# A change to a kernel

A Trainium2 kernel in raw Bass. Each change is traced through the code before it is run; then its result is given, and at the end why.

## The inputs

From the reference program:

~~~python
kernel_name = 'mk_early_fusion_d1_tok_img2048_r4_0b6e7c'
~~~

The reference program's inputs, by name, type and shape:

~~~text
x: float32 [8, 256, 64, 2]
txt: float32 [8, 128, 512]
L0_tok_log_dt: float32 [256]
L0_tok_B_ri: float32 [256, 64, 2]
L0_tok_inv_A_real: float32 [256, 64]
L0_tok_A_imag: float32 [256, 64]
L0_attn_Wq: float32 [512, 512]
L0_attn_Wk: float32 [128, 512]
L0_attn_Wv: float32 [128, 512]
L0_attn_Wo: float32 [512, 512]
L0_ffn_gate_w: float32 [64, 512]
L0_ffn_w_gate: float32 [64, 512, 352]
L0_ffn_w_up: float32 [64, 512, 352]
L0_ffn_w_down: float32 [64, 352, 512]
L0_ffn_sw_gate: float32 [512, 704]
L0_ffn_sw_up: float32 [512, 704]
L0_ffn_sw_down: float32 [704, 512]
~~~

## The kernel

This version passes the check below. Parts that the changes do not touch are left out, as marked.

~~~python
from contextlib import ExitStack
import numpy as np
import concourse.bass as bass
from concourse import mybir
F32 = mybir.dt.float32
F32R = mybir.dt.float32r
BF16 = mybir.dt.bfloat16
U32 = mybir.dt.uint32
ALU = mybir.AluOpType
ACT = mybir.ActivationFunctionType
AX = mybir.AxisListType
P = 128
# ... lines 13 to 29 left out
        self.KC, self.NT, self.SEQ, self.D, self.IS = D // P, SEQ // P, SEQ, D, IS
# ... lines 31 to 63 left out
class Late:
    def __init__(self, arena, KC, D, E, SEQ, CAP, I):
# ... lines 66 to 71 left out
        self.rows = part(arena, n, [3, D + E])
# ... lines 73 to 75 left out
        self.after = n
# ... lines 77 to 81 left out
def load_gate_up(sp, place, w_gate, w_up, p, done):
    for e in range(2):
        for g, w in enumerate((w_gate, w_up)):
            sp.dma_start(place[:, e, g], w[2 * p + e].rearrange("(p k) i -> p k i", p=P)).then_inc(done, 16)
def load_down(sp, place, w_down, p, done):
    I = w_down.shape[1]
    full = I // P
    for e in range(2):
        sp.dma_start(place[:, e, 0:full, :], w_down[2 * p + e][0:full * P, :].rearrange("(c p) d -> p c d", p=P))\
            .then_inc(done, 16)
        sp.dma_start(place[0:I - full * P, e, full, :], w_down[2 * p + e][full * P:I, :]).then_inc(done, 16)
def state_space_phase(nc, x, log_dt, B_ri, inv_A_real, A_imag, ident_in, h_dram, bulk, arena, late,
# ... lines 94 to 101 left out
    with ExitStack() as ctx:
# ... lines 103 to 106 left out
        def sem(name):
            return ctx.enter_context(nc.semaphore(name))
# ... lines 109 to 137 left out
        D = Wq.shape[1]
# ... lines 139 to 141 left out
        NW = len(weights)
        NX = NW - Wo.shape[0] // P
        rows = bulk[:, 0:NW * D].rearrange("p (n d) -> p n d", n=NW)
# ... lines 145 to 164 left out
        q_ready = sem("ss_q_ready")
# ... lines 166 to 182 left out
        def _(sp):
# ... lines 184 to 193 left out
            for n, (wm, o) in enumerate(weights):
                sp.dma_start(rows[:, n], wm[o * P:(o + 1) * P, :]).then_inc(w_loaded, 16)
# ... lines 196 to 210 left out
        def _(act):
# ... lines 212 to 215 left out
            nc.scalar.activation(minus_one, ident, ACT.Copy, scale=-1.0).then_inc(minus_ready, 1)
            def weights_low(n):
                act.wait_ge(w_left, n + 1)
                nc.scalar.activation(halves(n)[1], turned_bank(2), ACT.Copy).then_inc(w_lo_done, 1)
            for n in range(NW):
                act.wait_ge(w_turned, n + 1)
                nc.scalar.activation(halves(n)[0], turned_bank(n % 2), ACT.Copy).then_inc(w_hi_done, 1)
# ... lines 223 to 225 left out
            nc.scalar.activation(gwT[:], psK[:, NW % 2, 0:KC * NE].rearrange("p (k e) -> p k e", k=KC), ACT.Copy)\
# ... lines 227 to 230 left out
            nc.scalar.activation(minus_zi, Za[:, 1], ACT.Copy, scale=-1.0).then_inc(minus_zi_ready, 1)
# ... lines 232 to 236 left out
            def last_squares(q):
                hs = slice(q * QCH, (q + 1) * QCH)
# ... lines 239 to 243 left out
            for k in range(NCHUNK):
# ... lines 245 to 247 left out
                for s in range(2 if k < NCHUNK - 1 else 1):
                    nc.scalar.activation(out[:, k % 2, s].rearrange("p h b -> p (h b)"), result_bank(k, s), ACT.Copy)\
                        .then_inc(evacuated[s], 1)
                if k % 2 == 1 and k // 2 + 2 < HALF // QCH:
                    act.wait_ge(q_ready, k // 2 + 1)
                    last_squares(k // 2 + 2)
        @block.vector
        def _(dve):
# ... lines 256 to 330 left out
            def products(hs, old, new, z, count):
                nh = hs.stop - hs.start
                t = [bt[:, j * 2048:j * 2048 + nh * count].rearrange("p (h a) -> p h a", a=count) for j in range(2)]
                zb = [a[:, hs].rearrange("p (h a) -> p h a", a=1).to_broadcast([P, nh, count]) for a in z]
# ... lines 335 to 349 left out
            every = slice(0, HALF)
            for i in range(1, 4):
                n = 2 ** i
                m = link(sums(*products(every, slice(0, n), slice(n, 2 * n), power[i], n)))
            dve.sem_inc(q_half, 1)
            n = STEP // 4
            odd = products(every, slice(1, n, 2), slice(n + 1, 2 * n, 2), power[4], n // 2)
# ... lines 357 to 361 left out
            def basis(q):
                hs = slice(q * QCH, (q + 1) * QCH)
                n = STEP // 2
                wait(dve, q_ready, q)
                odd = products(hs, slice(1, n, 2), slice(n + 1, 2 * n, 2), power[5], n // 2)
                dve.wait_ge(q_squared, q + 2)
                even_powers(squares32[:, q % 2], hs, n)
                sums(*odd).then_inc(q_ready, 1)
            dve.wait_ge(w_turned, NW + 1)
            for k in range(NCHUNK):
                hs = slice(k * CHUNK, (k + 1) * CHUNK)
# ... lines 373 to 389 left out
        def _(pe):
# ... lines 391 to 403 left out
            def weights_left(n):
                pe.wait_ge(w_hi_done, n + 1)
                wait(pe, w_lo_done, n)
                for k in range(KC):
                    ks = slice(k * P, (k + 1) * P)
                    T.matmul(psK[:, 2, ks], rows[:, n, ks], ident, start=True, stop=False)
                    m = T.matmul(psK[:, 2, ks], minus_one, halves(n)[0][:, k, :], start=False, stop=True)
                m.then_inc(w_left, 1)
            for n in range(NW + 1):
                wait(pe, w_hi_done, n - 1)
                for k in range(KC):
                    ks = slice(k * P, (k + 1) * P)
                    if n < NW:
                        m = T.transpose(psK[:, n % 2, ks], rows[:, n, ks], ident)
# ... lines 418 to 424 left out
            for k in range(NCHUNK):
                pe.wait_ge(q_ready, k // 2 + 1)
# ... lines 427 to 430 left out
                for i in range(HPB):
                    for t in range(4):
                        for s in range(2):
                            half = slice(64 * s, 64 * s + 64)
# ... lines 435 to 440 left out
def shape_constants(B, SEQ, E, CAP):
    HD = 32
    NT = SEQ // P
    inv = (np.float32(1.0) / np.float32(10000.0) ** (np.arange(0, HD, 2, dtype=np.float32) / np.float32(HD))).astype(np.float32)
    f = np.arange(SEQ, dtype=np.float32)[:, None] * inv[None]
    emb = np.concatenate([f, f], axis=-1)
    sign = np.where(np.arange(HD) < HD // 2, -1.0, 1.0).astype(np.float32)
    tiles = lambda a: np.ascontiguousarray(a.reshape(NT, P, HD).transpose(1, 0, 2))
# ... lines 449 to 468 left out
def attention_phase(nc, h_dram, txt, tabs, WxT, WoT, gwT, acc, xrow, x2T_dram, slot_table, consts, bulk,
# ... lines 470 to 472 left out
    D = NA * STEP
    SEQ = S0 + txt.shape[1]
    NT = SEQ // P
    KC = D // P
    NH, NKV, HD = 16, 4, 32
    REP = NH // NKV
    NTILE = REP + 1
    E, TOPK, CAP = 64, 6, 64
    SPLIT = 3 * HD
    QR = SPLIT + 1
    NSLOT = E * CAP
    RING = 2 * REP
    EPS = 1e-5
    with ExitStack() as ctx:
        def sb(name, shape, dt=F32):
            return ctx.enter_context(nc.sbuf_tensor(name, shape, dt))
        def sem(name):
            return ctx.enter_context(nc.semaphore("at_" + name))
        ident = late.ident
        ones = sb("at_ones", [P, HD])
        upper = sb("at_upper", [P, 2, P], BF16)
        cos = sb("at_cos", [P, NT, HD])[:]
        sin = sb("at_sin", [P, NT, HD])[:]
# ... lines 496 to 510 left out
        r1 = part(arena, 10752, [NT, NTILE, P])
        r2 = part(arena, 12672, [2, NTILE, P])
        qhi = part(arena, 13952, [NTILE, SEQ], F32R)
        qlo = part(arena, 15872, [NTILE, SEQ], F32R)
        qb = part(late.arena, 7168, [REP, SEQ], BF16)
        kb = part(late.arena, 7936, [NKV, SEQ], BF16)
        vv = part(arena, 27008, [3, NT, NKV * HD])
        QT = part(arena, 17792, [NH + NKV, SEQ], F32R)[0:QR]
        maxes = sb("at_maxes", [P, 2, NT, HD])[:]
        mrow = sb("at_mrow", [P, 2, NT, HD])[:]
        PT = bulk[:].rearrange("p (r t q) -> p r t q", r=RING, t=NT)
        sT = part(arena, 28160, [SEQ])
        rcol = sb("at_rcol", [P, SEQ // HD])
        oT = part(arena, 25472, [NKV, SEQ])
        x2_rows = part(late.arena, 8704, [NT, D + E])
        x2_last = bulk[:, 7488:7488 + NT * (D + E)].rearrange("p (s d) -> p s d", s=NT)
        def x2_of(d):
            return x2_last if d == B - 1 else x2_rows
        x2T = sb("at_x2T", [P, KC, SEQ])
        lg = sb("at_lg", [P, NT, E])
        mx = sb("at_mx", [P, NT, 8])
        mi = sb("at_mi", [P, NT, 8], U32)
        mf = sb("at_mf", [P, NT, 8])
        nm = sb("at_nm", [P, NT])
        es = part(late.arena, late.after, [NT, E])
        ssum = sb("at_ssum", [P, NT])
        rsum = sb("at_rsum", [P, NT])
        iota = sb("at_iota", [P, E])
        slot0 = sb("at_slot0", [P, E])
        hot = sb("at_hot", [P, NT * TOPK, E], BF16)
        mask = sb("at_mask", [P, NT, E], BF16)
        base = sb("at_base", [P, E])
        pos = es
        over = lg[:]
        start = nc.sbuf_base
        hv = sb("at_hv", [P, NT * TOPK, E])
        threes = nc.alloc_sbuf_tensor_at("at_threes", [P, NT, TOPK // 2, E], BF16, offset=start)[:]
        sf = sb("at_sf", [P, NT * TOPK])
        si = sb("at_si", [P, 2, NT * TOPK], U32)
        tokf = sb("at_tokf", [P, NT])
        toki = sb("at_toki", [P, 2, NT], U32)
        upf = PT[:, 0, 0, 0:2 * P].rearrange("p (a t) -> p a t", a=2)
        ps = ctx.enter_context(nc.psum_tensor("at_ps", [P, 8, 512], F32))
        ident_ok = sem("ident_ok")
        consts_in, consts_ok, ones_ok, table_set = sem("consts_in"), sem("consts_ok"), sem("ones_ok"), sem("table_set")
        a_in, var_ready, rstd_ready, xn_ready = sem("a_in"), sem("var_ready"), sem("rstd_ready"), sem("xn_ready")
        x_turned, xhi_ready, xlo_ready = sem("x_turned"), sem("xhi_ready"), sem("xlo_ready")
        q_ready, kv_ready, rope_q, rope_k = sem("q_ready"), sem("kv_ready"), sem("rope_q"), sem("rope_k")
# ... lines 559 to 564 stand in the diff
        sums_done, pv_done = sem("sums_done"), sem("pv_done")
        divide_step, o_ready, ohi_ready, olo_ready = sem("divide_step"), sem("o_ready"), sem("ohi_ready"), sem("olo_ready")
        r_in, proj_done, h2_ready = sem("r_in"), sem("proj_done"), sem("h2_ready")
        var2_ready, rstd2_ready, x2_ready = sem("var2_ready"), sem("rstd2_ready"), sem("x2_ready")
        x2_turned, x2T_ready, logits_ready, lg_copied = sem("x2_turned"), sem("x2T_ready"), sem("logits_ready"), sem("lg_copied")
        gmax_ready, gexp_ready, mask_ready = sem("gmax_ready"), sem("gexp_ready"), sem("mask_ready")
        pos_ready, pos_read, place_ready = sem("pos_ready"), sem("pos_read"), sem("place_ready")
        slot_rows_ready, score_rows, slots_ready = sem("slot_rows_ready"), sem("score_rows"), sem("slots_ready")
        h2_stored, x2_stored, x2T_stored, scattered = sem("h2_stored"), sem("x2_stored"), sem("x2T_stored"), [sem(f"scattered{i}") for i in range(2)]
        stats_step, row_step, route_step = sem("stats_step"), sem("row_step"), sem("route_step")
        rstd_step, rstd_step2, slot_step = sem("rstd_step"), sem("rstd_step2"), sem("slot_step")
        w_staged = [sem(f"w_staged{i}") for i in range(3)]
        w_hi, w_lo = sem("w_hi"), sem("w_lo")
        pads_in, table_in, carried = sem("pads_in"), sem("table_in"), sem("carried")
        x2_in, x2hi_ready, x2lo_ready = sem("x2_in"), sem("x2hi_ready"), sem("x2lo_ready")
        s_gate_done, s_up_done, s_down_done = sem("s_gate_done"), sem("s_up_done"), sem("s_down_done")
        s_silu_done, s_mult_done = sem("s_silu_done"), sem("s_mult_done")
        s_hi_done, s_lo_done, so_ready = sem("s_hi_done"), sem("s_lo_done"), sem("so_ready")
        block = ctx.enter_context(nc.Block())
        SC, SW = shared.SC, shared.SW
        w_gate, w_up, w_down, sw_gate, sw_up, sw_down = experts
        pair_gu, pair_d = pair_places(bulk, KC, w_gate.shape[2], (w_gate.shape[2] + P - 1) // P, D)
        def piece(n):
            if n < 2 * KC:
                g, k = n // KC, n % KC
                return shared.gu_raw[:, 1, g, k, :], shared.gu[:, 0, g, k, :], shared.gu[:, 1, g, k, :]
            c = n - 2 * KC
            return shared.d_raw[0:SW[c], 1, c, :], shared.d[0:SW[c], 0, c, :], shared.d[0:SW[c], 1, c, :]
        PIECES = 2 * KC + SC
        PIECE_SLOT = {5 + n: (n,) for n in range(8)}
        def gate_bank(i, c):
            return (5, 3)[(i + c) % 2]
        def out_bank(s):
# ... lines 598 to 600 left out
        UNITS = NH * NT
        HALF_UNITS = UNITS // 2
# ... lines 603 to 621 left out
        STACK = 16 * (2 * 6 + P // HD)
        def unit(u):
            half, v = u // HALF_UNITS, u % HALF_UNITS
            return half, v // 2 % NT, v // (2 * NT), 2 * half + v % 2
        def raw_units(b, n):
            if b == 0 and n < REP:
                return 0, range(HALF_UNITS + PER_SLOT * n, HALF_UNITS + PER_SLOT * (n + 1))
            if -1 <= b < B - 1 and n >= RAW_FROM and (b >= 0 or n < RAW_FROM + REP):
                return b + 1, range(PER_SLOT * (n - RAW_FROM), PER_SLOT * (n - RAW_FROM + 1))
            return b + 1, ()
        def raw_bank(a, u):
            return (7, 4)[u % 2] if a == 0 and u >= HALF_UNITS else 5 + u % 2
        def flags(b):
            return tuple(0 <= b - k < B for k in range(-1, 4))
        ITERATIONS = range(-1, B)
        SCATTERS = NT * TOPK
        SCATTERED_LAST = 9
        @block.sync
        def _(sp):
            def rows_in(dst, b, done):
                for s in range(S0 // P):
                    sp.dma_start(dst[:, s, :].rearrange("p (a d) -> p a d", a=NA),
                                 h_dram[b, :, s * P:(s + 1) * P, :].rearrange("a p d -> p a d")).then_inc(done, 16)
                sp.dma_start(dst[:, S0 // P:NT, :], txt[b].rearrange("(s p) d -> p s d", p=P)).then_inc(done, 16)
            def stack(half):
                for g in (2 * half, 2 * half + 1):
                    rows = slice(HD * g, HD * (g + 1))
                    heads = slice(REP * g, REP * (g + 1))
                    for n, part in enumerate((qhi, qlo, qhi)):
                        sp.dma_start(QT[HD * n:HD * (n + 1), heads, :].bitcast(F32),
                                     part[rows, 0:REP, :].bitcast(F32)).then_inc(stacked[half], 16)
                    for n, part in enumerate((qhi, qhi, qlo)):
                        sp.dma_start(QT[HD * n:HD * (n + 1), NH + g, :].bitcast(F32),
                                     part[rows, REP, :].bitcast(F32)).then_inc(stacked[half], 16)
            def stack_max(half):
                heads = slice(half * NH // 2, (half + 1) * NH // 2)
                for j in range(P // HD):
# ... lines 659 to 665 stand in the diff
                    sp.dma_start(shared.gu_raw[:, 1, g], w.rearrange("(k p) i -> p k i", p=P)).then_inc(w_staged[g], 16)
                sp.wait_ge(x2T_stored, 16 * (B - 3))
                shared_rows_in(0)
            def shared_rows_in(i):
                wait(sp, s_up_done, SC * i)
                sp.dma_start(shared.x2_raw[:, 1], x2T_dram[i]).then_inc(x2_in, 16)
            def store_turned(d):
                sp.wait_ge(x2T_ready, KC * (d + 1))
                sp.dma_start(x2T_dram[d], x2T[:]).then_inc(x2T_stored, 16)
            def store_rows(d):
                sp.wait_ge(score_rows, d + 1)
                sp.dma_start(xrow[d * SEQ:(d + 1) * SEQ, :].rearrange("(s p) d -> p s d", p=P), x2_of(d))\
                    .then_inc(x2_stored, 16)
            def store_sums(c):
                sp.wait_ge(h2_ready, NT * (c + 1))
                sp.dma_start(acc[c * SEQ:(c + 1) * SEQ, :].rearrange("(s p) d -> p s d", p=P), hr[:])\
                    .then_inc(h2_stored, 16)
            rows_in(xn, 0, a_in)
            sp.dma_start(ident, ident_in).then_inc(ident_ok, 16)
            for dst, src in ((cos, cos_in), (sin, sin_in), (upf, upper_in),
                             (tokf[:], tok_in), (iota[:], slot_in[0]), (slot0[:], slot_in[1])):
                sp.dma_start(dst, src).then_inc(consts_in, 16)
            sp.wait_ge(ones_ok, 1)
            sp.dma_start(xrow[B * SEQ:B * SEQ + CAP, :], x2_rows[0:CAP, 0, :]).then_inc(pads_in, 16)
            sp.dma_start(acc[B * SEQ:B * SEQ + CAP, :], x2_rows[0:CAP, 0, 0:D]).then_inc(pads_in, 16)
            for b in ITERATIONS:
                nxt, main, prev, prev2, prev3 = flags(b)
                a, c, d, e = b + 1, b - 1, b - 2, b - 3
                if main:
                    wait(sp, scores_ready, NH * b)
                    stack(1)
                    if b > 0:
                        sp.wait_ge(mrow_ready, 2 * b + 2)
                        stack_max(1)
                if nxt and a + 1 < B:
# ... lines 701 to 714 left out
                if nxt:
                    sp.wait_ge(qhi_ready, NTILE * (a + 1))
                    sp.wait_ge(qlo_ready, NTILE * (a + 1))
                    wait(sp, scores_ready, NH * b + NH // 2)
                    stack(0)
                if nxt:
# ... lines 721 to 744 left out
            for done in scattered:
                sp.wait_ge(done, 16 * SCATTERS * B // 2)
# ... lines 747 to 751 left out
            for done in (h2_stored, x2_stored, x2T_stored):
                sp.wait_ge(done, 16 * B)
        @block.tensor
        def _(pe):
# ... lines 756 to 759 left out
                for n in steps:
                    k, (xa, wa) = n // 3, ((0, 0), (0, 1), (1, 0))[n % 3]
                    m = T.matmul(out, xs[:, xa, k, x_cols], ws[:, wa, k, w_cols], start=(n == 0),
                                 stop=(n == 3 * KC - 1))
                return m
            def scores(b, h):
                if h in (0, NH // 2):
                    pe.wait_ge(stacked[2 * h // NH], STACK * (b + 1))
                wait(pe, probs_ready, NH * b + h)
                for kt in range(NT):
                    m = T.matmul(ps[:, kt, 0:SEQ], QT[:, NH + h // REP, kt * P:(kt + 1) * P], QT[:, h, :],
                                 start=True, stop=True)
                m.then_inc(scores_ready, 1)
            def values(G, q):
                if not 0 <= G < NKV * B:
                    return
                b, g = G // NKV, G % NKV
                kt, sums = q % NT, 1 - q // NT
                if q == 0:
                    pe.wait_ge(probs_ready, REP * (G + 1))
                    wait(pe, divide_step, DIVIDE_STEPS * (G - 1) + 1 if G else 0)
                    wait(pe, max_ready, 0 if G else UNITS)
                if q == NT:
                    pe.wait_ge(v_copied, NT * (b + 1))
                    wait(pe, o_ready, G)
                for j in range(REP):
                    w = ones[:, :] if sums else vv[:, b % 3, kt, HD * g:HD * (g + 1)]
                    m = T.matmul(ps[HD * j:HD * (j + 1), 3 + sums, 0:SEQ], w, PT[:, (REP * G + j) % RING, kt, :],
                                 start=(kt == 0), stop=(kt == NT - 1))
                if q == NT - 1:
                    m.then_inc(sums_done, 1)
                if q == 2 * NT - 1:
                    m.then_inc(pv_done, 1)
# ... lines 793 to 801 stand in the diff
            def turn_x(a, k):
                if k == 0:
                    pe.wait_ge(xn_ready, NT * (a + 1))
                    wait(pe, max_ready, HALF_UNITS if a == 1 else UNITS * a)
                if k >= 2:
                    pe.wait_ge(xlo_ready, KC * a + k - 1)
                for s in range(NT):
                    m = T.transpose(ps[:, 5 + k % 2, s * P:(s + 1) * P], xn[:, s, k * P:(k + 1) * P], ident)
                m.then_inc(x_turned, 1)
            def project_q(a, s):
                pe.wait_ge(xhi_ready, KC * (a + 1))
                pe.wait_ge(xlo_ready, KC * (a + 1))
                wait(pe, rope_q, NT * a + s)
                product(ps[:, 5, 0:NH * HD], xT, slice(s * P, (s + 1) * P), WxT, slice(0, NH * HD)).then_inc(q_ready, 1)
            def project_kv(a, s):
                wait(pe, rope_k, NT * a + s)
                wait(pe, v_copied, NT * a + s)
                product(ps[:, 6, 0:2 * NKV * HD], xT, slice(s * P, (s + 1) * P), WxT,
                        slice(NH * HD, (NH + 2 * NKV) * HD)).then_inc(kv_ready, 1)
            def turn_heads(a, i):
                r = (REP, 0, 1, 2, 3)[i]
                if i == 0:
                    pe.wait_ge(rope_q, NT * (a + 1))
                    pe.wait_ge(rope_add, NT * (a + 1))
                    pe.wait_ge(v_copied, NT * (a + 1))
                if i >= 3:
                    pe.wait_ge(qlo_ready, NTILE * a + i - 2)
                if i == 2:
                    wait(pe, pos_read, a - 2)
                    wait(pe, max_ready, UNITS if a == 1 else 0)
                for s in range(NT):
                    m = T.transpose(ps[:, 5 + i % 3, s * P:(s + 1) * P], r1[:, s, r, :], ident)
                m.then_inc(heads_turned, 1)
            def project_out(c, i, bank=7):
# ... lines 836 to 845 left out
                m = product(ps[:, bank, :], oTs, slice(s * P, (s + 1) * P), WoT, slice(0, D),
# ... lines 847 to 904 left out
            for b in ITERATIONS:
                nxt, main, prev, prev2, prev3 = flags(b)
                a, c, d, e = b + 1, b - 1, b - 2, b - 3
                for n in range(NH):
                    G, steps = NKV * b + n // REP - 1, VALUE_STEPS[n % REP]
# ... lines 910 to 912 left out
                    turned = TURN_SLOT if nxt else LAST_TURN_SLOT
                    if prev2 and nxt and n == 3:
# ... lines 915 to 917 left out
                    if nxt and n == 0:
                        turn_x(a, 0)
                        turn_x(a, 1)
                    if nxt and n == 7:
# ... lines 922 to 926 left out
                    if prev2 and n == (4 if nxt else 5):
                        logits(d)
                    if prev2 and n == (6 if nxt else 7):
# ... lines 930 to 932 left out
                    if nxt and prev and n in OUT_FIRST:
# ... lines 934 to 936 left out
                    if nxt and n == 0:
# ... lines 938 to 941 left out
                    if nxt and n in KV_SLOT:
                        project_kv(a, KV_SLOT[n])
                    if prev2 and n in turned and (n == 2 or not nxt):
                        turn_x2(d, turned[n][0])
                    if nxt and n in Q_SLOT:
                        project_q(a, Q_SLOT[n])
                    if nxt and n == 7:
# ... lines 949 to 954 left out
                    if nxt and prev and n in OUT_SECOND:
# ... lines 956 to 963 left out
                project_out(B - 1, i, 0)
            logits(B - 2)
            for i in range(4, 12):
                project_out(B - 1, i, i // 4)
            shared_unit(0)
            places(B - 2)
            shared_unit(1)
            shared_unit(2)
            turn_x2(B - 1, 0, (0, 1))
            turn_x2(B - 1, 1, (0, 1))
            shared_unit(3)
            turn_x2(B - 1, 2, (0, 1))
            turn_x2(B - 1, 3, (0, 1))
            shared_unit(4)
            logits(B - 1, 0)
            for u in range(5, 9):
                shared_unit(u)
            places(B - 1)
            for u in range(9, SHARED_UNITS * EARLY):
                shared_unit(u)
        @block.scalar
        def _(act):
            A = nc.scalar
            act.wait_ge(ones_ok, 1)
            def normalised(a, s):
                act.wait_ge(rstd_ready, a + 1)
                A.activation(xn[:, s, :], xn[:, s, :], ACT.Identity, bias=shift[:, s:s + 1],
                             scale=rstd[:, s:s + 1]).then_inc(xn_ready, 1)
            def exponentials(b, n):
                N = NH * b + n
                if N >= RING:
                    act.wait_ge(pv_done, N // REP - 1)
                act.wait_ge(scores_ready, N + 1)
# ... lines 997 to 1011 stand in the diff
                A.activation(x2T[:, k, :], ps[:, bank, 0:SEQ], ACT.Copy).then_inc(x2T_ready, 1)
            def logits_copied(d, bank=7):
                act.wait_ge(logits_ready, d + 1)
                wait(act, mask_ready, d)
                wait(act, slot_rows_ready, d)
                A.activation(lg[:], ps[:, bank, 0:NT * E].rearrange("p (s e) -> p s e", s=NT), ACT.Copy)\
                    .then_inc(lg_copied, 1)
            def gate_exponentials(d):
                act.wait_ge(gmax_ready, d + 1)
                wait(act, score_rows, d)
                for s in range(NT):
                    A.activation(es[:, s, :], lg[:, s, :], ACT.Exp, bias=nm[:, s:s + 1],
                                 accum_out=ssum[:, s:s + 1]).then_inc(gexp_ready, 1)
            def normalised2(d):
                act.wait_ge(rstd2_ready, d + 1)
                if d == B - 1:
                    act.wait_ge(pv_done, NKV * B)
                else:
                    act.wait_ge(pads_in, 32)
                    wait(act, x2_stored, 16 * d)
                for s in range(NT):
                    A.activation(x2_of(d)[:, s, 0:D], hr[:, s, :], ACT.Identity, bias=shift2[:, s:s + 1],
                                 scale=rstd2[:, s:s + 1]).then_inc(x2_ready, 1)
            def shared_rows_hi(i):
                act.wait_ge(x2_in, 16 * (i + 1))
                A.activation(shared.x2[:, 0], shared.x2_raw[:, 1], ACT.Copy).then_inc(x2hi_ready, 1)
            def silu_shared(i, c):
                n = SC * i + c
                act.wait_ge(s_gate_done, n + 1)
                wait(act, s_mult_done, n)
                A.activation(shared.sil[0:SW[c], :], ps[0:SW[c], gate_bank(i, c), 0:SEQ], ACT.Silu)\
                    .then_inc(s_silu_done, 1)
            def hi_shared(i, c):
                act.wait_ge(s_mult_done, SC * i + c + 1)
                if c == 0:
                    wait(act, s_down_done, NT * i)
                A.activation(shared.h[0:SW[c], 0, c, :], shared.sh[0:SW[c], c % 2, :], ACT.Copy).then_inc(s_hi_done, 1)
            def out_hi(G):
                act.wait_ge(o_ready, G + 1)
                wait(act, proj_done, NT * (G // NKV))
                A.activation(oTs[:, 0, G % NKV, :], oT[:, G % NKV, :], ACT.Copy).then_inc(ohi_ready, 1)
            def weights_hi(m):
                raw, hi, lo = piece(m)
                act.wait_ge(w_staged[min(m // KC, 2)], 16 * SC if m >= 2 * KC else 16)
                A.activation(hi, raw, ACT.Copy).then_inc(w_hi, 1)
            for s in range(NT):
                normalised(0, s)
            act.wait_ge(consts_in, 16 * 6)
            A.activation(upper[:], upf, ACT.Copy).then_inc(consts_ok, 1)
            for b in ITERATIONS:
                nxt, main, prev, prev2, prev3 = flags(b)
                a, c, d, e = b + 1, b - 1, b - 2, b - 3
                for n in range(NH):
                    if main:
                        exponentials(b, n)
                    if nxt and n - 1 in KV_SLOT:
                        s = KV_SLOT[n - 1]
                        act.wait_ge(kv_ready, NT * a + s + 1)
                        act.wait_ge(rope_k, NT * a + s + 1)
                        if s == 0:
                            wait(act, pv_done, NKV * (a - 2))
                        A.activation(vv[:, a % 3, s, :], ps[:, 6, P:2 * P], ACT.Copy).then_inc(v_copied, 1)
                    if nxt and n in BF16_SLOT:
                        bf16_heads(a, BF16_SLOT[n])
                    if nxt and n == 0:
                        for k in range(KC):
                            act.wait_ge(x_turned, KC * a + k + 1)
                            A.activation(xT[:, 0, k, :], ps[:, 5 + k % 2, 0:SEQ], ACT.Copy).then_inc(xhi_ready, 1)
                    if prev2 and n == (4 if nxt else 5):
                        logits_copied(d)
                    for k in (TURN_SLOT if nxt else LAST_TURN_SLOT).get(n, ()) if prev2 else ():
                        x2_copied(d, k)
                    for k in DIVIDED.get(n, ()):
                        if 0 <= NKV * b + k < NKV * B:
                            out_hi(NKV * b + k)
                    if nxt and n == 7:
                        for i in range(NTILE):
                            act.wait_ge(heads_turned, NTILE * a + i + 1)
                            if i == 0 and a >= 1:
# ... lines 1091 to 1098 stand in the diff
                        normalised2(d)
                    if nxt and a + 1 < B and n >= NH - NT:
                        normalised(a + 1, n - (NH - NT))
                    if b == B - 1:
                        for m in PIECE_SLOT.get(n, ()):
                            weights_hi(m)
                        if n == 14:
                            shared_rows_hi(0)
                        if n in LAST_DIVIDED:
                            out_hi(NKV * B + LAST_DIVIDED[n])
            normalised2(B - 2)
            out_hi(NKV * B - 2)
            x2_copied(B - 2, 0, 7)
            out_hi(NKV * B - 1)
            for k in range(1, KC):
                x2_copied(B - 2, k, (7, 6)[k % 2])
            logits_copied(B - 2)
            gate_exponentials(B - 2)
            for m in range(2 * KC, PIECES):
                weights_hi(m)
            normalised2(B - 1)
            silu_shared(0, 0)
            x2_copied(B - 1, 0, 0)
            x2_copied(B - 1, 1, 1)
            hi_shared(0, 0)
            silu_shared(0, 1)
            x2_copied(B - 1, 2, 0)
            x2_copied(B - 1, 3, 1)
            hi_shared(0, 1)
            logits_copied(B - 1, 0)
            silu_shared(0, 2)
            hi_shared(0, 2)
            gate_exponentials(B - 1)
# ... lines 1132 to 1141 left out
        def _(dve):
# ... lines 1143 to 1146 left out
            V.memset(kb, 0.0)
# ... lines 1148 to 1172 left out
            def rope(a, s, bank, heads, ready, used):
                half = HD // 2
                dve.wait_ge(ready, NT * a + s + 1)
                wait(dve, rope_add, NT * a + s - 1)
                if a >= 1:
                    dve.wait_ge(heads_turned, NTILE * a)
                x = ps[:, bank, 0:heads * HD].rearrange("p (g r d) -> p g r d", g=NKV, d=HD)
                tiles = slice(0, REP) if heads == NH else slice(REP, NTILE)
# ... lines 1181 to 1186 left out
                V.tensor_tensor(o1, x, table(cos, slice(0, HD)), ALU.mult)
                V.tensor_tensor(o2[:, :, :, 0:half], x[:, :, :, half:HD], table(sin, slice(0, half)), ALU.mult)
                V.tensor_tensor(o2[:, :, :, half:HD], x[:, :, :, 0:half], table(sin, slice(half, HD)), ALU.mult)\
                    .then_inc(used, 1)
            def q_lo(a, i):
                r = (REP, 0, 1, 2, 3)[i]
                dve.wait_ge(qhi_ready, NTILE * a + i + 1)
                V.tensor_tensor(qlo[:, r, :], ps[:, 5 + i % 3, 0:SEQ], qhi[:, r, :].bitcast(F32), ALU.subtract)\
                    .then_inc(qlo_ready, 1)
            def row_maximum(a, u):
                half, s, r, g = unit(u)
                dve.wait_ge(raw_scores, UNITS * a + u + 1)
                if u % HALF_UNITS == 0:
                    wait(dve, mrow_ready, 2 * (a - 1) + half + 1)
                h = REP * (g % 2) + r
                V.tensor_reduce(maxes[:, half, s, h:h + 1], ps[:, raw_bank(a, u), 0:SEQ], AX.X, ALU.max, negate=True)\
                    .then_inc(max_ready, 1)
            def max_row(a, half):
                dve.wait_ge(max_ready, UNITS * a + HALF_UNITS * (half + 1))
# ... lines 1206 to 1209 left out
            def invert_sums(G):
# ... lines 1211 to 1215 left out
                link(V.reciprocal(rcol[:], sT.rearrange("p (c w) -> p c w", w=HD)[:, :, 0]), divide_step)
                link(V.transpose(sT, rcol[:].rearrange("p (c w) -> p c w", w=1).to_broadcast([P, SEQ // HD, HD])),
# ... lines 1218 to 1296 left out
            for b in ITERATIONS:
                nxt, main, prev, prev2, prev3 = flags(b)
                a, c, d, e = b + 1, b - 1, b - 2, b - 3
                for n in range(NH):
# ... lines 1301 to 1303 left out
                    if n % REP == 0:
                        divide(NKV * b + n // REP - 2)
                    if nxt and prev and n in RESIDUAL_SLOT:
# ... lines 1307 to 1311 left out
                    if nxt and a + 1 < B and n == 4:
                        statistics(a + 1)
                    if nxt and n == 0:
# ... lines 1315 to 1321 left out
                    if nxt and n - 1 in KV_SLOT:
                        rope(a, KV_SLOT[n - 1], 6, NKV, kv_ready, rope_k)
                    if nxt and n - 1 in Q_SLOT:
                        rope(a, Q_SLOT[n - 1], 5, NH, q_ready, rope_q)
                    if nxt and n == 7:
                        for i in range(NTILE):
                            q_lo(a, i)
                    if prev2:
                        routing(d, n if nxt else n - 1)
                    for u in units[2:4]:
                        row_maximum(of, u)
                    if n % REP == REP - 2:
                        invert_sums(NKV * b + n // REP - 1)
                    for u in units[4:]:
                        row_maximum(of, u)
                    if nxt and n in (NH * 3 // 4 - 1, NH - 1) and (a > 0 or n < NH - 1):
                        max_row(a, (n - RAW_FROM) // REP)
                    if b == 0 and n == REP - 1:
# ... lines 1340 to 1385 left out
            mult_shared(0, 2)
            lo_shared(0, 2)
            routing(B - 1, 5)
            mult_shared(0, 3)
            lo_shared(0, 3)
            routing(B - 1, 6)
            for c in range(4, SC):
                mult_shared(0, c)
                lo_shared(0, c)
            slots(B - 1)
            for s in range(NT):
                out_shared(0, s)
                if s == 0:
                    shared_rows_lo(1)
            for i in range(1, EARLY):
                for c in range(SC):
                    mult_shared(i, c)
                    lo_shared(i, c)
                for s in range(NT):
                    out_shared(i, s)
                    if s == 0:
                        shared_rows_lo(i + 1)
        @block.gpsimd
        def _(pool):
            G = nc.gpsimd
            G.dma_start(slot_table, consts).then_inc(table_set, 16)
            pool.wait_ge(table_set, 16)
            pool.wait_ge(ones_ok, 1)
            def inverse_deviation(a):
                pool.wait_ge(var_ready, a + 1)
                G.tensor_tensor(rstd[:], ve[:], mhalf[:], ALU.pow).then_inc(rstd_step, 1)
                pool.wait_ge(rstd_step, a + 1)
                G.tensor_tensor(shift[:], shift[:], rstd[:], ALU.mult).then_inc(rstd_ready, 1)
            def rope_sum(a, s):
# ... lines 1420 to 1425 stand in the diff
                                ALU.subtract).then_inc(olo_ready, 1)
            def places(d):
                pool.wait_ge(place_ready, d + 1)
                G.tensor_tensor(pos, pos, wide(slot0), ALU.add).then_inc(slot_step, 1)
                pool.wait_ge(slot_step, 2 * d + 1)
                G.tensor_tensor(pos, pos, over, ALU.add).then_inc(slot_step, 1)
                pool.wait_ge(slot_step, 2 * d + 2)
                for s in range(NT):
                    ks = slice(s * TOPK, (s + 1) * TOPK)
                    ins = G.tensor_tensor(hv[:, ks, :], hot[:, ks, :], pos[:, s:s + 1, :].to_broadcast([P, TOPK, E]),
                                          ALU.mult)
                ins.then_inc(slot_rows_ready, 1)
            def inverse_deviation2(d):
                pool.wait_ge(var2_ready, d + 1)
                G.tensor_tensor(rstd2[:], ve2[:], mhalf[:], ALU.pow).then_inc(rstd_step2, 1)
                pool.wait_ge(rstd_step2, d + 1)
                G.tensor_tensor(shift2[:], shift2[:], rstd2[:], ALU.mult).then_inc(rstd2_ready, 1)
            def scatter(e, first, last):
                pool.wait_ge(slots_ready, e + 1)
                for m in range(first, last):
                    G.indirect_dma_start(slot_table, bass.IndirectOffsetOnAxis(ap=si[:, e % 2, m:m + 1], axis=0),
                                         toki[:, e % 2, m // TOPK:m // TOPK + 1], None, bounds_check=NSLOT - 1,
                                         oob_is_err=False, compute_op=ALU.bypass).then_inc(scattered[e % 2], 16)
            def add_shared(i):
                pool.wait_ge(so_ready, NT * (i + 1))
                pool.wait_ge(h2_stored, 16 * (B - 1))
                for half in range(2):
                    cols = slice(half * D // 2, (half + 1) * D // 2)
                    wait(pool, added[half], 16 * i)
                    G.dma_start(acc[i * SEQ:(i + 1) * SEQ, cols].rearrange("(s p) d -> p s d", p=P),
                                shared.so[:, :, cols], accum_op=ALU.add).then_inc(added[half], 16)
            inverse_deviation(0)
            for b in ITERATIONS:
                nxt, main, prev, prev2, prev3 = flags(b)
                a, c, d, e = b + 1, b - 1, b - 2, b - 3
                for n in range(NH):
                    for k in DIVIDED.get(n, ()):
                        if 0 <= NKV * b + k < NKV * B:
# ... lines 1464 to 1469 stand in the diff
                        places(d)
                    if prev2 and n == 0:
                        inverse_deviation2(d)
                    if prev3 and b < B - 1 and n >= RAW_FROM:
                        first = SCATTERS * (n - RAW_FROM) // (NH - RAW_FROM)
                        last = SCATTERS * (n - RAW_FROM + 1) // (NH - RAW_FROM)
                        for m in range(first, last):
                            pool.wait_ge(max_ready, UNITS * a + 1 + UNITS * m // SCATTERS)
                            scatter(e, m, m + 1)
                    if b == B - 1 and 2 <= n < 8:
                        scatter(e, 3 * (n - 2), 3 * (n - 1))
                    if b == B - 1 and n == 12:
                        inverse_deviation2(B - 2)
                    if b == B - 1 and n in LAST_DIVIDED:
                        out_lo(NKV * B + LAST_DIVIDED[n])
                    if b == B - 1 and n in LAST_SCATTERS:
                        scatter(d, *LAST_SCATTERS[n])
            out_lo(NKV * B - 2)
            out_lo(NKV * B - 1)
            scatter(B - 3, SCATTERED_LAST, SCATTERS)
            inverse_deviation2(B - 1)
            places(B - 2)
            scatter(B - 2, 0, SCATTERS // 2)
            places(B - 1)
            scatter(B - 2, SCATTERS // 2, SCATTERS)
            scatter(B - 1, 0, SCATTERS // 2)
            add_shared(0)
            scatter(B - 1, SCATTERS // 2, SCATTERS)
            pool.wait_ge(x2_stored, 16 * B)
            wait_apart(pool, table_in, 32, carried)
            for p in range(2):
                G.indirect_dma_start(late.rows[:, p, :], None, xrow,
                                     bass.IndirectOffsetOnAxis(ap=late.gather[:, p:p + 1], axis=0))\
# ... lines 1503 to 1507 left out
def experts_phase(nc, acc, xrow, x2T_dram, slot_table, w_gate, w_up, w_down, bulk, shared, staged, added,
                  late, rows_in, staged1):
    E, D, I = w_gate.shape
# ... lines 1511 to 1513 left out
    NT = SEQ // P
# ... lines 1515 to 1520 left out
    UNITS = SHARED_UNITS * (NSEQ - EARLY)
# ... lines 1522 to 1538 left out
    with ExitStack() as ctx:
        def sb(name, shape, dt=F32):
            return ctx.enter_context(nc.sbuf_tensor(name, shape, dt))
        def sem(name):
            return ctx.enter_context(nc.semaphore(name))
        ident, gather_all, scatter_all, xg = late.ident, late.gather, late.scatter, late.rows
# ... lines 1545 to 1664 left out
        def _(act):
            A = nc.scalar
            def split_x2(i):
                act.wait_ge(x2_in, 16 * (i - EARLY))
                A.activation(shared.x2[:, 0], shared.x2_raw[:, 1], ACT.Copy).then_inc(x2hi_ready, 1)
            def after_unit(u):
# ... lines 1671 to 1673 left out
                if step < 2 * SC and g == 0:
                    act.wait_ge(s_gate_done, n + 1)
                    wait(act, s_mult_done, n)
                    A.activation(shared.sil[0:SW[c], :], ps[0:SW[c], gate_bank(c), 0:SEQ], ACT.Silu)\
                        .then_inc(s_silu_done, 1)
                if step < 2 * SC and g == 1:
# ... lines 1680 to 1682 left out
                    A.activation(shared.h[0:SW[c], 0, c, :], shared.sh[0:SW[c], c % 2, :], ACT.Copy)\
# ... lines 1684 to 1688 left out
            for p in range(PAIRS):
# ... lines 1690 to 1693 left out
                A.activation(sil[:], ps[:, 1, 0:I], ACT.Silu).then_inc(silu_done, 1)
# ... lines 1695 to 1700 left out
                A.activation(y[:, p % 2, 0, :], ps[0:CAP, 4, :], ACT.Copy).then_inc(ya_ready, 1)
# ... lines 1702 to 1776 left out
        def _(pool):
            G = nc.gpsimd
            def add_pair(p):
                for e in range(2):
                    for half in range(2):
                        cols = slice(half * D // 2, (half + 1) * D // 2)
# ... lines 1783 to 1786 left out
            def add_shared(i):
                wait(pool, so_ready, NT * (i - EARLY + 1))
                for half in range(2):
                    cols = slice(half * D // 2, (half + 1) * D // 2)
# ... lines 1791 to 1813 left out
def build(nc, a, out):
# ... lines 1815 to 1826 left out
    with ExitStack() as outer:
        bulk = outer.enter_context(nc.sbuf_tensor("bulk", [P, 2 * 4 * (SEQ // P) * SEQ], F32))
        start = nc.sbuf_base
        assert start % 32 == 0
        arena = Arena(nc, "arena", outer.enter_context(nc.sbuf_tensor("arena", [P, ARENA], F32)), start)
        start = nc.sbuf_base
        assert start % 32 == 0
        late = Late(Arena(nc, "late", outer.enter_context(nc.sbuf_tensor("late", [P, LATE], F32)), start),
# ... lines 1835 to 1854 left out
def kernel(**inputs):
# ... lines 1856 to 1860 left out
    D = inputs["txt"].shape[2]
# ... lines 1862 to 1871 left out
~~~

## The check

Each version is built for the chip and then run in the instruction-level simulator with its race detector on. The run must end, and the outputs must be finite and agree with the reference within bounds. A version can fail by a data race, a semaphore race, a deadlock, NaN or inf, wrong values, a read of memory that it has not written, or a refusal by the build. The simulator fills memory that was never written with NaN and refuses most reads of bytes that still belong to an earlier tile. The race detector takes semaphore waits and drains, with what follows from them, as order. Queue order serves between TensorE's matmuls and transposes, except in the row-tile case below; on another engine it does not order a compute instruction's write after an earlier compute instruction's read, whatever the distance. It also counts as data races, when nothing orders them, two engines on one PSUM bank and 32-partition quadrant, reads included; two matmuls from different row tiles of one tiling mode into one bank and quadrant; and two Pool instructions in which different Q7 cores both read or both write the same 16 partitions, the cores being counted from each operand's start partition. A wait on an engine's compute instruction covers its earlier compute instructions. Most reads of SBUF or PSUM bytes last written under another tensor's name are refused, padding included.

## Change 1, to the kernel above

~~~diff
--- before.py
+++ after.py
@@ -559,6 +559,7 @@
         rope_add, v_copied = sem("rope_add"), sem("v_copied")
         heads_turned, qhi_ready, qlo_ready, qb_ready = sem("heads_turned"), sem("qhi_ready"), sem("qlo_ready"), sem("qb_ready")
         stacked = [sem(f"stacked{i}") for i in range(2)]
+        kb_ready = sem("kb_ready")
         raw_scores, max_ready = sem("raw_scores"), sem("max_ready")
         mrow_ready = sem("mrow_ready")
         scores_ready, probs_ready = sem("scores_ready"), sem("probs_ready")
@@ -659,7 +660,7 @@
                     sp.dma_start(QT[SPLIT:QR, heads, :].rearrange("p h (s j q) -> p h s j q", s=NT, q=HD)[:, :, :, j, :]
                                  .bitcast(F32), mrow[HD * j:HD * j + NH // 2, half, :, :]).then_inc(stacked[half], 16)
             def load_shared_weights():
-                for done, count in ((q_ready, NT), (kv_ready, NT), (heads_turned, NTILE), (qb_ready, NTILE),
+                for done, count in ((q_ready, NT), (kv_ready, NT), (heads_turned, NTILE), (qb_ready, REP), (kb_ready, NKV),
                                     (stacked[0], STACK), (stacked[1], STACK)):
                     sp.wait_ge(done, count * B)
                 for g, w in enumerate((sw_gate, sw_up)):
@@ -793,9 +794,10 @@
             def raw(a, u):
                 half, s, r, g = unit(u)
                 if u % (2 * NT) == 0 and half == 0:
-                    pe.wait_ge(qb_ready, NTILE * a + 2 + r)
+                    pe.wait_ge(qb_ready, REP * a + 1 + r)
                 if u < 2:
-                    pe.wait_ge(qlo_ready, NTILE * (a + 1))
+                    pe.wait_ge(kb_ready, NKV * (a + 1))
+                    pe.wait_ge(qlo_ready, NTILE * a + 4 + u)
                 wait(pe, max_ready, UNITS * a + u - 1)
                 T.matmul(ps[:, raw_bank(a, u), 0:SEQ], qb[:, r, s * P:(s + 1) * P], kb[:, g, :],
                          start=True, stop=True).then_inc(raw_scores, 1)
@@ -997,15 +999,9 @@
                 A.activation(PT[:, N % RING, :, :], ps[:, 0:NT, 0:SEQ], ACT.Exp, scale=float(HD) ** -0.5)\
                     .then_inc(probs_ready, 1)
             def bf16_heads(a, i):
-                r = (REP, 0, 1, 2, 3)[i]
+                r = i - 1
                 act.wait_ge(qhi_ready, NTILE * a + i + 1)
-                if r < REP:
-                    A.activation(qb[:, r, :], qhi[:, r, :].bitcast(F32), ACT.Copy).then_inc(qb_ready, 1)
-                    return
-                for g in range(NKV):
-                    rows = slice(HD * g, HD * (g + 1))
-                    m = A.activation(kb[rows, g, :], qhi[rows, REP, :].bitcast(F32), ACT.Copy)
-                m.then_inc(qb_ready, 1)
+                A.activation(qb[:, r, :], qhi[:, r, :].bitcast(F32), ACT.Copy).then_inc(qb_ready, 1)
             def x2_copied(d, k, bank=7):
                 act.wait_ge(x2_turned, KC * d + k + 1)
                 wait(act, x2T_stored, 16 * d)
@@ -1091,8 +1087,7 @@
                                 act.wait_ge(stacked[1], STACK * a)
                             A.activation(qhi[:, (REP, 0, 1, 2, 3)[i], :], ps[:, 5 + i % 3, 0:SEQ], ACT.Copy)\
                                 .then_inc(qhi_ready, 1)
-                            if i in (1, 2):
-                                bf16_heads(a, i - 1)
+                        bf16_heads(a, 1)
                     if prev2 and n == (5 if nxt else 6):
                         gate_exponentials(d)
                     if prev2 and n == 1:
@@ -1420,6 +1415,12 @@
                 pool.wait_ge(rope_q, NT * a + s + 1)
                 pool.wait_ge(rope_k, NT * a + s + 1)
                 G.tensor_tensor(r1[:, s], r1[:, s], r2[:, s % 2], ALU.add).then_inc(rope_add, 1)
+            def bf16_keys(a):
+                pool.wait_ge(qhi_ready, NTILE * a + 1)
+                for g in range(NKV):
+                    rows = slice(HD * g, HD * (g + 1))
+                    G.tensor_copy(kb[rows, g, :], qhi[rows, REP, :].bitcast(F32)).then_inc(kb_ready, 1)
+                pool.wait_ge(kb_ready, NKV * (a + 1))
             def out_lo(N):
                 pool.wait_ge(ohi_ready, N + 1)
                 G.tensor_tensor(oTs[:, 1, N % NKV, :], oT[:, N % NKV, :], oTs[:, 0, N % NKV, :].bitcast(F32),
@@ -1464,6 +1465,8 @@
                             out_lo(NKV * b + k)
                     if nxt and n - 1 in KV_SLOT:
                         rope_sum(a, KV_SLOT[n - 1])
+                    if nxt and n == 7:
+                        bf16_keys(a)
                     if nxt and a + 1 < B and n == 4:
                         inverse_deviation(a + 1)
                     if prev2 and n == (7 if nxt else 8):
~~~

### Trace

1. The hunks in order:
- New semaphore `kb_ready`.
- `load_shared_weights` waits `qb_ready` at REP*B and `kb_ready` at NKV*B instead of `qb_ready` at NTILE*B.
- `raw`: thresholds for `qb_ready` (REP*a+1+r), `kb_ready` (NKV*(a+1)) and `qlo_ready` (NTILE*a+4+u), for banks 5 and 6.
- `bf16_heads`: only `qb[:, r]` with r = i-1; the `kb` copies leave ACT.
- ACT slot n == 7: one `bf16_heads(a, 1)` after the five `qhi` copies, replacing calls for i = 0 and 1.
- Pool: `bf16_keys(a)` copies four 32-partition blocks of `qhi[:, REP]` to `kb`, increments `kb_ready` four times, then waits.
- Pool slot n == 7 calls it, after `rope_sum` and before `places`.

2. Constants. `scatter(e, 3 * (n - 2), 3 * (n - 1))` for n = 2..7 issues 18 = NT*TOPK, so NT = 3 and SEQ = 384. NTILE = 5, REP = NKV = 4, UNITS = 48, HALF_UNITS = 24.

3. `qb_ready` counts. Previously the in-loop calls did i = 0 (keys) and i = 1; the total had to reach NTILE per batch, so `BF16_SLOT` (its definition is left out) must supply i = 2, 3, 4. Now i = 1 inline gives r = 0, and the slots give r = 1, 2, 3: four per batch. `raw` at u = 0, 6, 12, 18 waits 4a+1, 4a+2, 4a+3, 4a+4; for a = 0 that is 1..4, for a = 1 it is 5..8. Each old threshold 5a+2+r named the same copy. Half 1 starts after all four. `load_shared_weights` at 4B matches the last total.

4. `kb_ready` counts. Pool adds 4 per batch; PE waits 4, 8, ... at u < 2, and a lower threshold is never used. Can increments of the next batch meet an earlier wait? The next batch's copies wait for `qhi_ready` 5(a+1)+1, which needs `turn_heads(a+1, 0)`, issued on PE after raw(a)'s waits. No ambiguity.

5. Bank reuse in `raw`. `turn_heads` uses 5 + i%3: i = 0..4 in banks 5, 6, 7, 5, 6. Unit 0 writes bank 5, whose last readers are the ACT copy and `q_lo` of i = 3. The wait for 5a+4 names `q_lo(a, 3)`, and `q_lo` itself waits `qhi_ready` 5a+4, so both readers are done. Unit 1 writes bank 6 and waits 5a+5, i = 4. Bank 7's i = 2 readers precede i = 3 on DVE, so even unit 0's wait covers them. The smaller threshold is exact.

6. Pool reading `qhi[rows, REP]`. ACT copies i = 0 to index REP and increments to 5a+1; Pool waits `NTILE * a + 1`. Read after write is ordered. The next overwrite, ACT's i = 0 for a+1, waits `heads_turned` 5(a+1)+1; PE issued that transpose after raw(a, 0), which had waited for all four key copies. The reverse direction holds as well. The later weight load over the arena waits `kb_ready` NKV*B.

7. Pool writing `kb`. Earlier readers are raw(a-1) matmuls. For a = 1, the second half of batch 0 runs at b = 0, n < 4, before `turn_heads(1, 0)` at n = 7. MATMULs complete in program order, as the Trainium skill's TensorE page says, so `heads_turned`, then `qhi_ready`, orders them before the Pool writes.

8. The zero blocks and first write. `V.memset(kb, 0.0)` is on DVE before the ropes. Pool's wait leads back through `qhi_ready`, `heads_turned`, and `rope_q` to DVE instructions after the memset; a wait covers earlier instructions of that engine. Each g overwrites its own diagonal block, leaving the zeros. PE reaches both through `kb_ready`.

9. Legality. `qhi` and `kb` are SBUF parts, so GpSimd touches no PSUM. Starts are 0, 32, 64, 96 with 32 partitions; dtypes are fp32 view in, bf16 out, on `tensor_copy`. Input and output partitions agree. One more semaphore fits by the printed lists, among the 256 on the core, of which some are reserved.

10. Q7 cores. Counted from the operand start, each copy uses cores 0 and 1, on partitions 32g..32g+31. The four copies touch disjoint partitions, so they do not clash with each other. Against full-width Pool instructions they do: partitions 32..47 are core 2's there and core 0's here. The following instructions sit behind `pool.wait_ge(kb_ready, NKV * (a + 1))`, which closes that side, for `places` at n = 7 too.

11. Which preceding Pool instructions are ordered? `turn_heads(a, 0)` waits `rope_add` 3(a+1), so `qhi_ready` implies the last `rope_sum` of this batch and everything before it on Pool. Could something lie between that `rope_sum` and the copies? Candidates are `inverse_deviation(a+1)`, placed after `rope_sum` at n = 4, and `out_lo` in a slot of `DIVIDED`. `KV_SLOT` and `DIVIDED` are left out. If the last KV slot is 4 or later, its `rope_sum` falls at n >= 5 and covers the n = 4 pair. An `out_lo` after it would touch `oT` and `oTs`, different tensors from `kb` and `qhi` but the same partitions. The printed lines show no definite uncovered one. This remains the open risk.

12. Deadlock. Can Pool block at n = 7 on something it must itself produce later? `qhi_ready` 5a+1 needs `rope_add` 3(a+1). A KV slot of 7 would put the DVE rope at n = 8, behind `q_lo` at n = 7, which cannot have worked; hence all `rope_sum` calls come at n <= 7, ahead of `bf16_keys` in the loop body. Heads i = 0 does not need `pos_read`. `out_lo` at n <= 7 waits on ACT's `out_hi`, which ACT issues before its `qhi` copies. `places(d)` now follows the keys, but `logits_copied(d)` at n = 4 waits only for count d of `slot_rows_ready`, from the previous trip. At b = -1 only the a = 0 chain exists and it runs through.

13. ACT side. The removed key copies had only the `qhi_ready` wait; `bf16_heads(a, 1)` still waits 5a+2, and overwriting `qb[:, 0]` is behind the same `heads_turned` wait as in step 7. PE's raw(a, 0) needs `qb` 4a+1, issued at ACT n = 7 with no dependence on PE's n = 8.

14. Values. The same rounding of keys to bf16 feeds only the raw scores from which row maxima are taken; the full scores use `QT`. No numeric shift of weight is expected.

15. Weighing: counts, banks and both directions of `kb` and `qhi` close. The riskiest access is the 32-partition Pool copy beside full-width Pool work; the `qhi_ready` wait behind `rope_add` closes the front and the trailing `kb_ready` wait the back, save for slots in left-out tables. The forecast is a pass, with a Q7 data race as the main alternative.

Verdict before the run: it passes the check (chance of passing: 77 in 100).

### Result

The version failed with a data race.

~~~text
RaceCondition: Serialization hazard (Pool instruction with Q7 core 2 reading SBUF partitions 32-47 then Pool instruction with Q7 core 0 reading SBUF partitions 32-47): the earlier instruction completes at semaphore $191 >= 288 and engine Pool has only waited for $191 >= 0 when the current instruction issues; two Q7 cores both reading, or both writing, the same 16 SBUF partitions at the same time can corrupt data and hang the Pool engine (seen on trn2 hardware). Make the Pool engine wait for the earlier instruction's completion before it issues the current one.
Earlier instruction:
I-10271 :  PL DMACopy out=[dt.uint32@slot_table_set:[[1, 4096], [1, 1]]] in=[dt.uint32@at_toki_set+2:[[6, 128], [1, 1]], dt.uint32@at_si_set+17:[[36, 128], [1, 1]], R[Pool_val_4095_10269]] queue=qPoolDynamic mode=Copy oob_is_err=False cce_op=AluOpType.bypass single_packet=False ant_dge_precooked=False  update:S[at_scattered0]+=16
Current instruction:
I-10299 :  PL TensorCopy out=[dt.bfloat16@late_view13_1744_set+49536:[[1536, 32], [1, 384]]] in=[dt.float32@arena_view21_1741_set+62976:[[1920, 32], [1, 384]]]  update:S[at_kb_ready]++1
~~~

## Trying a fix

The earlier instruction is the last scatter of batch 0: index column `si+17`, 18 scatters of 16 each, so `at_scattered0` reaches 288. The current one is the g = 1 copy in the added `bf16_keys`, where core 0 reads partitions 32-47, which core 2 reads for the scatter. Scatters of e = b-3 are issued in trip b at `n >= RAW_FROM`, likely slots 8 to 15; the copies come at n == 7 of the next trip, where a = e+5. The `qhi_ready` wait covers earlier Pool compute through `rope_add`, but not this DMA, which completes at its own semaphore's count, and Pool waited for 0 of it. A repair can wait for batch a-5's full count at the head of `bf16_keys`; older batches were waited for one trip before.

~~~diff
--- before.py
+++ after.py
@@ -1418,4 +1418,6 @@
             def bf16_keys(a):
                 pool.wait_ge(qhi_ready, NTILE * a + 1)
+                if a >= 5:
+                    pool.wait_ge(scattered[(a - 5) % 2], 16 * SCATTERS * ((a - 5) // 2 + 1))
                 for g in range(NKV):
                     rows = slice(HD * g, HD * (g + 1))
~~~

At a = 5 the wait is 288 on `scattered[0]`, at a = 6 it is 288 on `scattered[1]`, at a = 7 it is 576 on the first again. Every counted scatter is issued earlier on Pool, so no cycle arises, and later increments are issued after the wait. Trips before this one ran the same compute instructions on Pool without a report, which weighs for a pass. A Pool access in a left-out line or a fault in the last trips remains possible. Chance of passing: 88 in 100.

The patched version passed the check.

The run confirms the cause and the forecast; the patched version was not run on a chip. It cures the fault: Pool still copies the keys, behind the completion of the scatters. Given up is overlap between the previous trip's scatters and the copies. The g = 0 copy did not need the wait, which could stand just before g = 1. The slots 8 to 15 were a guess at the left-out `RAW_FROM`, marked likely.

## Why change 1 failed

Deciding is the check's rule that different Q7 cores may not, when nothing orders them, both read the same 16 partitions in two Pool instructions, with the cores counted from each operand's start partition; the message applies it to a Pool-issued DMA's index read. Before the change the key copies ran on ACT, so no 32-partition compute copy stood beside the scatters on Pool. The message says that this kind of hazard was seen on trn2 hardware, and to the race detector nothing in the failing code orders the pair; whether a chip is exposed to corruption or a hang by this pair is not shown. No chip run is shown.

The trace in hindsight. Step 11 went wrong. It asked which preceding Pool instructions were ordered and listed only `inverse_deviation(a+1)` and `out_lo`, both compute instructions. It left out `G.indirect_dma_start(slot_table, ...)` in `scatter`, which is printed in full, and took `qhi_ready` behind `rope_add` to cover "everything before it on Pool".

The failing version's printed Pool block has no wait on `scattered`, which was the sign to look for.

Step 10 had the right core arithmetic for 32..47 and stopped at compute neighbours. Its trailing `kb_ready` wait orders only what follows the copies. Step 15 repeated the error by saying the `rope_add` chain "closes the front". The worry over `out_lo` was no shown fault: the patched version keeps the offset copies, adds no wait for `out_lo`, and passes. The counts in steps 3 to 5 stand.

To carry over. When a Pool compute instruction starting at a partition other than 0 is added, list the Pool instructions before and after it in which a different Q7 core reads, or writes, the same 16 partitions as it does, including Pool-issued DMAs whose offsets lie in SBUF. For each such DMA before it, look for a wait that covers the DMA's own completion semaphore; a later Pool compute instruction's increment does not.
